# A change to a kernel

A Trainium2 kernel in raw Bass. Each change is traced through the code before it is run; then its result is given, and at the end why.

## The inputs

From the reference program:

~~~python
kernel_name = 'mk_conv_seq_d4_conv_nhwc768_r2_ee526c'
~~~

The reference program's inputs, by name, type and shape:

~~~text
x: float32 [2, 64, 64, 384]
L0_conv_w1: float32 [2, 8, 48, 48]
L0_conv_b1: float32 [2, 8, 48]
L0_conv_w2: float32 [2, 8, 48, 48]
L0_conv_b2: float32 [2, 8, 48]
L1_conv_ln1_g: float32 [384]
L1_conv_ln1_b: float32 [384]
L1_conv_ln2_g: float32 [384]
L1_conv_ln2_b: float32 [384]
L1_conv_w1: float32 [2, 8, 48, 48]
L1_conv_b1: float32 [2, 8, 48]
L1_conv_w2: float32 [2, 8, 48, 48]
L1_conv_b2: float32 [2, 8, 48]
L1_conv_mlp_w1: float32 [384, 1536]
L1_conv_mlp_b1: float32 [1536]
L1_conv_mlp_w2: float32 [1536, 384]
L1_conv_mlp_b2: float32 [384]
L2_conv_w1r: float32 [48, 48]
L2_conv_w1i: float32 [48, 48]
L2_conv_b1: float32 [48, 2]
L2_conv_w2r: float32 [48, 48]
L2_conv_w2i: float32 [48, 48]
L2_conv_b2: float32 [48, 2]
L3_conv_w1: float32 [8, 48, 48, 2]
L3_conv_b1: float32 [8, 48, 2]
L3_conv_w2: float32 [8, 48, 48, 2]
L3_conv_b2: float32 [8, 48, 2]
~~~

## The kernel

This version passes the check below. Parts that the changes do not touch are left out, as marked.

~~~python
from contextlib import ExitStack
import concourse.bass as bass
from concourse import mybir
ALU = mybir.AluOpType
ACT = mybir.ActivationFunctionType
F32 = mybir.dt.float32
F32R = mybir.dt.float32r
P = 128
BATCH, SIDE, CHANNELS = 2, 64, 384
BLOCKS, BLOCK = 8, 48
PAIR = 2 * BLOCK
PAIRS = CHANNELS // PAIR
HALF = SIDE // 2
# ... lines 14 to 24 left out
LAYERS = 4
SPAN = BATCH * HALF
CHAN = 8
CHUNKS = BLOCK // CHAN
TWINS = CHUNKS // 2
PIECES = ((0, 0), (0, 1), (1, 1), (1, 0))
ROWCHUNK = 8
ROWCHUNKS = SIDE // ROWCHUNK
PARTS = 4
PART_ROWS = SIDE // PARTS
COLS = 8
RING = CHUNKS
AHEAD = 3
STATS = PAIRS + 1
# ... lines 39 to 45 stand in the diff
W_COLS = BIAS + 1
MINUS = ROWS
READY_SECOND = MINUS + BLOCK
READY_BIAS = READY_SECOND + PAIR
W_ALL = READY_BIAS + 1
W_STEPS = 6
class Layer:
    def __init__(self, index, kh, forward, inverse, act, shrink, norm):
# ... lines 54 to 61 stand in the diff
        self.n = len(sizes)
        self.f1_at = [0, 3, 6] if self.full else [0, 1, 2]
        self.centre_at = [0, 0, 1, 2, 2, 3]
        self.f5_at = [2, 3, 4, 5, 6, 7] if self.full else [1, 1, 2, 2, 3, 3]
    def column(self, slot):
        if slot >= SPAN:
            return slot - SPAN, C_D2B
        return slot, C_D2A if slot < BATCH else C_D2
LAYER = [Layer(0, SIDE, 1.0, 1.0 / SIDE, ACT.Relu, True, False),
         Layer(1, HALF, 1.0 / SIDE, 1.0, ACT.Gelu, False, True),
         Layer(2, SIDE, 1.0 / SIDE, 1.0, ACT.Relu, True, False),
         Layer(3, SIDE, 1.0 / SIDE, 1.0, ACT.Relu, True, False)]
SEGMENTS = [(0, BLOCKS), (BLOCKS, 2 * BLOCKS), (2 * BLOCKS, 4 * BLOCKS)]
UNITS = LAYERS * PAIRS
def layer_of(g):
    return LAYER[g // BLOCKS]
# ... lines 78 to 97 stand in the diff
    return unit % 3 if unit < 2 * PAIRS else (unit - 2 * PAIRS) % 3
def uses_before(unit):
# ... lines 100 to 109 stand in the diff
    return sum(TWINS * (2 if leads(n) else 4) for n in range(g)) + k * (2 if leads(g) else 4)
def z_shared_before(g, k=0):
    return sum(2 * TWINS for n in range(g) if leads(n)) + (2 * k if leads(g) else 0)
def at_slot(order, t):
    return [k for k, slot in enumerate(order) if slot == t]
def iterate(engine, count, body):
    body(0, False)
    with engine.Fori(1, count - 1) as i:
        body(i, False)
    body(count - 1, True)
# ... lines 120 to 124 left out
def build(nc, x, consts, spectral, lncols, ln1, cols, w1, w2, b2, out):
    with ExitStack() as ctx:
        def sb(name, shape):
            return ctx.enter_context(nc.sbuf_tensor(name, shape, F32))
        def sbr(name, shape):
            return ctx.enter_context(nc.sbuf_tensor(name, shape, F32R))
        def sem(name):
            return ctx.enter_context(nc.semaphore(name))
        after = [nc.dram_tensor(f"after_{n}", (BATCH, SIDE * SIDE, CHANNELS), F32).ap() for n in range(4)]
        layer_in = [x, after[0], after[2], after[3]]
        layer_out = [after[0], after[1], after[3], out]
        const = sb("const", [P, C_COLS])
        lnrow = sb("lnrow", [P, 2, CHANNELS])
# ... lines 138 to 150 left out
        with ExitStack() as scope:
            def sb(name, shape, dtype=F32):
                return scope.enter_context(nc.sbuf_tensor(name, shape, dtype))
            xs.extend([sb("xs1", [P, SIDE, PAIR]), sb("xs2", [P, SIDE, PAIR])])
            with nc.sbuf_tensor("wraw", [P, WPART], F32) as wraw:
                pass
# ... lines 157 to 163 stand in the diff
            v = sb("v", [P, 2, SIDE, BLOCK])
            wstage = sb("wstage", [P, 2, 2, W_COLS])
            w = [sb(f"w{n}", [P, 2, W_ALL]) for n in range(2)]
        with ExitStack() as scope:
            def sb(name, shape, dtype=F32):
                return scope.enter_context(nc.sbuf_tensor(name, shape, dtype))
# ... lines 170 to 180 left out
            sb("rest2", [P, SIDE * STATS * 6 + RING * CHAN * SIDE - 2 * 4 * CHANNELS - KC * TOKENS])
            with nc.sbuf_tensor("w2raw", [P, KC * HIDDEN], F32) as w2raw:
                pass
            w2l = sb("w2l", [P, KC * HIDDEN], F32R)
            w2h = sb("w2h", [P, KC * HIDDEN], F32R)
            gl = sb("gl", [P, 4, TOKENS], F32R)
            xh = sb("xh", [P, 2, 4, CHANNELS])
            mth[0] = sb("mth0", [P, KC, TOKENS], F32R)
# ... lines 189 to 196 stand in the diff
        s_first, s_second, s_const, s_wts = sem("s_first"), sem("s_second"), sem("s_const"), sem("s_wts")
        x_loaded = [sem(f"x_loaded{n}") for n in range(3)]
        stored = [sem(f"stored{n}") for n in range(3)]
        x_first = sem("x_first")
        w_loaded, w_ready = [sem("w_loaded0"), sem("w_loaded1")], sem("w_ready")
        f1_done, f2_done, m1_done, m2_done = sem("f1_done"), sem("f2_done"), sem("m1_done"), sem("m2_done")
        f5_done, f6_done = sem("f5_done"), sem("f6_done")
# ... lines 204 to 212 stand in the diff
        w1_loaded, w1_low = sem("w1_loaded"), sem("w1_low")
        w2_loaded, w2_high, w2_low = sem("w2_loaded"), sem("w2_high"), sem("w2_low")
        m_loaded = [sem("m_loaded0"), sem("m_loaded1")]
        m_stored = [sem("m_stored0"), sem("m_stored1")]
        st2_done, mv2_ready, rs2_step, rstd2_ready = sem("st2_done"), sem("mv2_ready"), sem("rs2_step"), sem("rstd2_ready")
        xh_ready, skip_ready = sem("xh_ready"), sem("skip_ready")
        head_copied, tail_copied = sem("head_copied"), sem("tail_copied")
        turned, mt_ready, mt_high, mt_low = sem("turned"), sem("mt_ready"), sem("mt_high"), sem("mt_low")
        mm1_done, g_ready, g_high, g_low = sem("mm1_done"), sem("g_ready"), sem("g_high"), sem("g_low")
        mm2_done, om_ready = sem("mm2_done"), sem("om_ready")
        def basis(col, width=P):
            return const[:, col:col + width]
        ident = basis(C_ID)
# ... lines 226 to 230 left out
        def residual(g, first, rows):
            n = g % 2
            return xs[buffer_of(g // 2)][:, first:first + rows, n * BLOCK:(n + 1) * BLOCK]
        def spectrum_piece(g, k, j, a, banks):
            first = 2 * k * CHAN + j
            to = z[a * SIDE:(a + 1) * SIDE, g % 2, :, first:first + 2 * CHAN - 1:2]
            data = ps[j * SIDE:(j + 1) * SIDE, banks[0]:banks[1] + 1, :]
# ... lines 238 to 244 left out
        block = ctx.enter_context(nc.Block())
        @block.sync
        def _(sp):
            def load_weights(unit):
                layer, i = unit // PAIRS, unit % PAIRS
                if unit >= 2:
                    sp.wait_ge(w_ready, W_STEPS * (unit - 1))
# ... lines 252 to 254 left out
            def load_rows(unit, b, part, rows=PART_ROWS):
                first = part * PART_ROWS
                sp.dma_start(xs[buffer_of(unit)][b * SIDE:(b + 1) * SIDE, first:first + rows, :],
                             image(layer_in[unit // PAIRS], b, first, rows, unit)
                             ).then_inc(x_loaded[buffer_of(unit)], 16)
            def load_tile(r, n):
                for b in range(BATCH):
                    sp.dma_start(xm[b * SIDE:(b + 1) * SIDE, r], tile_view(after[1], b, n)).then_inc(m_loaded[r], 16)
            def load_unit(unit):
                for part in range(PARTS):
                    for b in range(BATCH):
# ... lines 266 to 272 stand in the diff
                                                         part * PART_ROWS:(part + 1) * PART_ROWS, :]
                                     ).then_inc(stored[buffer_of(unit)], 16)
                    if unit == 2 * PAIRS - 1 and part == 1:
                        sp.wait_ge(stored[buffer_of(unit)], LOADS * uses_before(unit) + 2 * 16 * BATCH)
                        load_tile(1, 1)
            def wait_stored(unit):
                sp.wait_ge(stored[buffer_of(unit)], LOADS * (uses_before(unit) + 1))
            def split_loads():
                for m in range(WPARTS):
                    if m:
                        sp.wait_ge(wpart_high, m)
                    sp.dma_start(wraw[:, :], w1[m // 2 * P:(m // 2 + 1) * P, m % 2 * WPART:(m % 2 + 1) * WPART]
                                 ).then_inc(wpart_loaded, 16)
            def units(first, last):
                load_weights(first + 2)
                for unit in range(first, last):
                    if unit == 2 * PAIRS - 1:
# ... lines 290 to 294 left out
                        sp.wait_ge(f2_done, groups_before(2 * BLOCKS))
# ... lines 296 to 300 left out
                    if unit == 2 * PAIRS - 3:
# ... lines 302 to 304 left out
                        sp.dma_start(b2row[:, :], b2.partition_broadcast(P)).then_inc(s_wts, 16)
                    elif unit + 3 < last:
                        wait_stored(unit)
                        if unit < PAIRS:
                            sp.wait_ge(st_done, SIDE * (unit + 1 if unit < PAIRS - 1 else STATS))
                        load_unit(unit + 3)
            def token_mlp_moves():
                wait_stored(2 * PAIRS - 1)
                def body(i, last):
                    for r in range(2):
                        if last and r == 1:
                            sp.wait_ge(m_stored[0], 16 * BATCH * TILES // 2)
                            sp.wait_ge(m_stored[1], 16 * BATCH * (TILES // 2 - 1))
# ... lines 318 to 320 left out
                        sp.wait_ge(om_ready, 4 * (r + 1) + i * 8)
# ... lines 322 to 327 left out
                sp.wait_ge(m_stored[1], 16 * BATCH * TILES // 2)
                sp.wait_ge(tail_copied, 1)
            sp.dma_start(const[:, 0:C_D2], consts[:, 0:C_D2]).then_inc(s_first, 16)
# ... lines 331 to 333 left out
            sp.dma_start(const[:, C_D2:C_ID], consts[:, C_D2:C_ID]).then_inc(s_second, 16)
# ... lines 335 to 338 left out
            sp.dma_start(const[:, C_ID:], consts[:, C_ID:]).then_inc(s_const, 16)
# ... lines 340 to 344 left out
            sp.dma_start(lncol[:, :, :], lncols).then_inc(s_wts, 16)
            sp.dma_start(colp[:, :], cols).then_inc(s_wts, 16)
# ... lines 347 to 355 left out
        def _(pe):
            def f1(g, k):
                L = layer_of(g)
                chunk = CHUNKS * g + 2 * k + 1
                if L.norm and g == BLOCKS:
                    pe.wait_ge(rows_ready, SIDE)
                elif L.norm:
                    pe.wait_ge(xn_ready, chunk - CHUNKS * (BLOCKS + 1) + 1)
                else:
                    pe.wait_ge(xt_ready, chunk + 1 - (CHUNKS * BLOCKS if L.index > 1 else 0))
                free = z_before(g, k - 1 if leads(g) and k == TWINS - 1 else k)
                shared = z_shared_before(g, k - 1 if k == TWINS - 1 else 0)
                if free:
                    pe.wait_ge(z_ready, free)
                if shared:
# ... lines 371 to 377 stand in the diff
                        rows = slice(b * SIDE, (b + 1) * SIDE)
                        for j in range(2):
                            mm = pe.matmul(ps[j * SIDE:(j + 1) * SIDE, banks[b], c * SPAN:(c + 1) * SPAN],
                                           xn[rows, slot, first + j, :], const[rows, C_D1:C_D1 + SPAN],
                                           start=True, stop=True)
                mm.then_inc(f1_done, 1)
            def f2(g, t):
                L = layer_of(g)
                if t == 0:
                    pe.wait_ge(z_ready, z_before(g + 1))
                    if leads(g):
                        pe.wait_ge(z_shared, z_shared_before(g + 1))
# ... lines 390 to 392 left out
                start, size = L.groups[t]
                for n in range(size):
                    slot, col = L.column(start + n)
                    for a in range(2):
                        mm = pe.matmul(ps[a * SIDE:a * SIDE + BLOCK, F2_BANK, n * L.kh:(n + 1) * L.kh],
                                       z[:, g % 2, slot, :], basis(col + a * SIDE, L.kh), start=True, stop=True)
                mm.then_inc(f2_done, 1)
            def m1(g, t):
                L = layer_of(g)
# ... lines 402 to 404 left out
                n = groups_before(g) + t
                pe.wait_ge(zf_ready, n + 1)
                width = L.groups[t][1] * L.kh
                for rows in (slice(0, SIDE), slice(SIDE, ROWS)):
                    mm = pe.matmul(ps[rows, M1_BANK, 0:width], w[unit % 2][0:MIX, g % 2, rows],
                                   zf[0:MIX, n % 2, 0:width], start=True, stop=True)
                mm.then_inc(m1_done, 1)
            def m2(g, t):
# ... lines 413 to 421 stand in the diff
                    for c in range(size):
                        col = READY_SECOND if start + c < SPAN else MINUS
                        for a in range(2):
                            for k in (0, HALF):
                                mm = pe.matmul(ps[a * SIDE + k:a * SIDE + k + HALF, bank, c * BLOCK:(c + 1) * BLOCK],
                                               h[0:ROWS, n % 2, c * SIDE + k:c * SIDE + k + HALF],
                                               mix[0:ROWS, g % 2, col + a * BLOCK:col + (a + 1) * BLOCK],
# ... lines 429 to 442 stand in the diff
                n = CHUNKS * g + k
# ... lines 444 to 462 stand in the diff
                if k == 0:
# ... lines 464 to 476 stand in the diff
                for g in range(first, last):
                    L = layer_of(g)
                    for t in range(L.n):
                        if t:
                            m1(g, t - 1)
                        elif g > first:
                            m1(g - 1, layer_of(g - 1).n - 1)
# ... lines 484 to 500 stand in the diff
                            f5(g - 1, k)
                        if t:
                            m2(g, t - 1)
                        elif g > first:
                            m2(g - 1, layer_of(g - 1).n - 1)
                g = last - 1
                m1(g, layer_of(g).n - 1)
                for k in range(L.first_rows, 4):
                    f6(g - 1, k)
                m2(g, layer_of(g).n - 1)
                f6(g - 1, 4)
# ... lines 512 to 517 left out
            def turn(r, i, k):
# ... lines 519 to 522 left out
                for j in range(4):
                    mm = pe.transpose(ps[:, TURN_BANKS[k % 2], j * P:(j + 1) * P],
                                      xh[:, r, j, k * P:(k + 1) * P], ident)
                mm.then_inc(turned, 1)
            def token_mlp():
                def first(r, i, n):
# ... lines 529 to 534 left out
                    for k in range(KC):
                        at = slice(k * HIDDEN + n * P, k * HIDDEN + (n + 1) * P)
                        for m, (a, b) in enumerate([(w1h, mth), (w1h, mtl), (w1l, mth)]):
                            mm = pe.matmul(ps[:, MM1_BANKS[n % 2], :], a[:, at], b[r][:, k, :],
                                           start=k == 0 and m == 0, stop=k == KC - 1 and m == 2)
                    mm.then_inc(mm1_done, 1)
                def second(r, i, n):
# ... lines 542 to 547 left out
                    for j in range(4):
                        part = slice(j * P, (j + 1) * P)
                        for m, (a, b) in enumerate([(gh, w2h), (gh, w2l), (gl, w2h)]):
                            mm = pe.matmul(ps[:, MM2_BANKS[j], 0:CHANNELS], a[:, n % 4, part], b[:, at],
                                           start=n == 0 and m == 0, stop=n == HC - 1 and m == 2)
                        if n == HC - 1:
                            mm.then_inc(mm2_done, 1)
# ... lines 555 to 575 left out
        def _(act):
            def f1(g, k, pieces):
                act.wait_ge(f1_done, TWINS * g + k + 1)
                banks = LEAD_BANKS[k] if leads(g) else F1_BANKS
                for j, a in pieces:
                    to, data = spectrum_piece(g, k, j, a, banks)
                    act.activation(to, data, ACT.Copy, scale=layer_of(g).forward).then_inc(z_ready, 1)
            def normalise_row(r):
                if r == 0:
                    act.wait_ge(f1_done, TWINS * BLOCKS)
                    act.wait_ge(x_loaded[buffer_of(PAIRS)], LOADS * (uses_before(PAIRS) + 1))
                if r % ROWCHUNK == 0:
                    act.wait_ge(rstd_ready, r // ROWCHUNK + 1)
                act.activation(xn[:, :, :, r], xs[buffer_of(PAIRS)][:, r, 0:BLOCK].rearrange("p (k c) -> p k c", c=CHAN),
                               ACT.Identity, scale=rstd[:, r:r + 1], bias=shift[:, r:r + 1]).then_inc(rows_ready, 1)
            def f2(g, t):
                L = layer_of(g)
# ... lines 593 to 595 left out
                to, data = zf[0:MIX, n % 2, 0:width], ps[0:MIX, F2_BANK, 0:width]
                if not L.norm:
                    act.activation(to, data, ACT.Copy).then_inc(zf_ready, 1)
                    return
                block = g - BLOCKS
                if g == BLOCKS and t == 0:
                    act.wait_ge(s_wts, 48)
                    act.wait_ge(col_ready, 1)
# ... lines 604 to 606 left out
                else:
                    done.then_inc(zf_part, 1)
                    act.wait_ge(zf_part, block + 1)
                    step = slice(0, BATCH * L.kh, L.kh)
                    act.activation(zf[0:BLOCK, n % 2, step], ps[0:BLOCK, F2_BANK, step], ACT.Identity,
                                   scale=lncol[0:BLOCK, 0, block:block + 1],
                                   bias=lncol[0:BLOCK, 1, block:block + 1]).then_inc(zf_ready, 1)
            def m1(g, t):
                L = layer_of(g)
                n = groups_before(g) + t
                act.wait_ge(m1_done, n + 1)
                width = L.groups[t][1] * L.kh
                act.activation(h[0:ROWS, n % 2, 0:width], ps[0:ROWS, M1_BANK, 0:width],
                               L.act, bias=w[g // 2 % 2][0:ROWS, g % 2, READY_BIAS:W_ALL]).then_inc(h_ready, 1)
# ... lines 621 to 633 stand in the diff
                    act.wait_ge(f6_done, ROWCHUNKS * (g - 1))
                act.activation(v[:, g % 2, :, k * CHAN:(k + 1) * CHAN],
                               ps[:, bank, :].rearrange("p (c h) -> p h c", h=SIDE), ACT.Copy,
                               scale=layer_of(g).inverse).then_inc(v_ready, 1)
            def split(m):
                act.wait_ge(wpart_loaded, 16 * (m + 1))
                act.activation(w1h[:, m * WPART:(m + 1) * WPART], wraw[:, :], ACT.Copy).then_inc(wpart_high, 1)
            def spectral(first, last):
                if LAYER[first // BLOCKS].norm:
# ... lines 643 to 646 left out
                for g in range(first, last):
                    L = layer_of(g)
# ... lines 649 to 697 left out
            def token_mlp():
                def first(r, i, n):
                    act.wait_ge(mm1_done, HC * r + n + 1 + i * (2 * HC))
                    wait_past(act, g_low, HC * r + n - 1 + i * (2 * HC))
                    act.activation(g[:, n % 2, :], ps[:, MM1_BANKS[n % 2], :], ACT.Gelu,
                                   bias=colp[:, n:n + 1]).then_inc(g_ready, 1)
                    act.wait_ge(g_ready, HC * r + n + 1 + i * (2 * HC))
                    act.activation(gh[:, n % 4, :], g[:, n % 2, :], ACT.Copy).then_inc(g_high, 1)
# ... lines 706 to 708 left out
                        if 0 <= t - TURN_AT < KC and following:
                            turn(*following, t - TURN_AT)
                def body(i, last):
                    tile(0, i, (1, i))
                    tile(1, i, None if last else (0, i + 1))
# ... lines 714 to 720 stand in the diff
                for n in range(HC // 2):
                    split_second(n)
                for k in range(KC):
                    turn(0, 0, k)
                for n in range(HC // 2, HC):
# ... lines 726 to 728 left out
                act.activation(xs[buffer_of(2 * PAIRS)][:, SIDE - 4:, :], om[:, 1, :, 0:PAIR],
                               ACT.Copy).then_inc(tail_copied, 1)
# ... lines 731 to 734 left out
        @block.vector
        def _(dve):
            def f1(g, k):
                dve.wait_ge(f1_done, TWINS * g + k + 1)
                for j, a in PIECES[2:4]:
                    to, data = spectrum_piece(g, k, j, a, LEAD_BANKS[k])
# ... lines 741 to 783 stand in the diff
                        data = xs[buffer_of(g // 2)][:, r, :]
                        if last:
                            data = data[:, g % 2 * BLOCK:(g % 2 + 1) * BLOCK]
                        dve.bn_stats(st[:, r, g - PAIRS + 1 if last else g // 2, :], data).then_inc(st_done, 1)
                    if g == BLOCKS - 1:
                        dve.wait_ge(st_done, (STATS - 1) * SIDE + (k + 1) * ROWCHUNK)
                        for r in range(k * ROWCHUNK, (k + 1) * ROWCHUNK):
                            dve.bn_aggr(mv[:, r, :], st[:, r].rearrange("p a b -> p (a b)")).then_inc(mv_ready, 1)
            def centre(n):
                g, k = BLOCKS + n // CHUNKS, n % CHUNKS
                unit = g // 2
                if n == CHUNKS:
                    dve.wait_ge(mv_ready, SIDE)
                    dve.wait_ge(rstd_ready, ROWCHUNKS)
# ... lines 798 to 801 left out
                to = xn[:, n % RING]
                mean = mv[:, :, 0].unsqueeze(1).to_broadcast([P, CHAN, SIDE])
                dve.tensor_tensor(to, channels(g, k), mean, ALU.subtract).then_inc(centred, 1)
                dve.wait_ge(centred, n - CHUNKS + 1)
                dve.tensor_tensor(to, to, rstd[:, :].unsqueeze(1).to_broadcast([P, CHAN, SIDE]),
                                  ALU.mult).then_inc(xn_ready, 1)
# ... lines 808 to 814 left out
            def spectral(first, last):
                norm = LAYER[first // BLOCKS].norm
                for k in range(TWINS):
                    f1(first, k)
                if norm:
                    for n in range(CHUNKS, CHUNKS + AHEAD):
                        centre(n)
                for g in range(first, last):
                    L = layer_of(g)
                    for t in range(L.n):
# ... lines 825 to 835 stand in the diff
                        if t:
                            m2(g, t - 1)
                        elif g > first:
                            m2(g - 1, layer_of(g - 1).n - 1)
                        if norm:
                            n = 2 * (L.n * (g - last + 2) + t) - L.n
# ... lines 842 to 844 left out
                g = last - 1
                for k in range(L.first_rows, 4):
                    f6(g - 1, k)
                m2(g, layer_of(g).n - 1)
# ... lines 849 to 865 left out
            def normalise(r, i):
                dve.wait_ge(mv2_ready, 4 * (r + 1) + i * 8)
                dve.wait_ge(rstd2_ready, r + 1 + i * 2)
                for j in range(4):
                    dve.tensor_scalar(xh[:, r, j, :], xm[:, r, j, :], mv2[:, r, j, 0:1], rstd2[:, r, j:j + 1],
                                      ALU.subtract, ALU.mult).then_inc(xh_ready, 1)
# ... lines 872 to 883 left out
            def token_mlp():
# ... lines 885 to 888 left out
                def results(r, i):
                    dve.wait_ge(skip_ready, r + 1 + i * 2)
                    wait_past(dve, m_stored[r], i * (16 * BATCH))
                    for j in range(4):
                        dve.wait_ge(mm2_done, 4 * r + j + 1 + i * 8)
                        dve.tensor_tensor(om[:, r, j, :], ps[:, MM2_BANKS[j], 0:CHANNELS], xm[:, r, j, :],
                                          ALU.add).then_inc(om_ready, 1)
# ... lines 896 to 914 left out
            dve.memset(ps[HALF:SIDE, F2_BANK, :], 0.0).then_inc(gap_clear, 1)
# ... lines 916 to 919 left out
            dve.memset(ps[HALF:SIDE, F2_BANK, :], 0.0).then_inc(gap_clear, 1)
            spectral(*SEGMENTS[2])
        @block.gpsimd
        def _(pool):
            pool.memset(power[:, :], -0.5).then_inc(rs_step, 1)
            pool.memset(eps[:, :], LN_EPS).then_inc(rs_step, 1)
            def weights(unit):
                gelu = LAYER[unit // PAIRS].act == ACT.Gelu
                pool.wait_ge(w_loaded[unit % 2], 16 * (unit // 2 + 1))
                if unit >= 2:
                    pool.wait_ge(m2_done, groups_before(2 * unit - 2))
                n = unit % 2
                imag = SECOND + BLOCK
                src, to = wstage[0:MIX, n], w[n][0:MIX]
                one, row = wstage[0:ROWS, n], w[n][0:ROWS]
                minus = const[0:MIX, C_SIGN:C_SIGN + 1].unsqueeze(1).to_broadcast([MIX, 2, SIDE])
                pool.tensor_tensor(to[:, :, 0:SIDE], src[:, :, 0:SIDE], minus, ALU.mult).then_inc(w_ready, 1)
                pool.tensor_copy(to[:, :, SIDE:ROWS], src[:, :, SIDE:ROWS]).then_inc(w_ready, 1)
                real = C_SIGN + (2 if gelu else 1)
                ready_imag = READY_SECOND + BLOCK
                pool.tensor_scalar(row[:, :, READY_SECOND:ready_imag], one[:, :, SECOND:imag], const[0:ROWS, real:real + 1], None,
                                   ALU.mult).then_inc(w_ready, 1)
                if gelu:
                    pool.tensor_scalar(row[:, :, ready_imag:READY_BIAS], one[:, :, imag:BIAS],
                                       const[0:ROWS, C_SIGN + 3:C_SIGN + 4], None, ALU.mult).then_inc(w_ready, 1)
                else:
                    pool.tensor_copy(row[:, :, ready_imag:READY_BIAS], one[:, :, imag:BIAS]).then_inc(w_ready, 1)
                pool.tensor_copy(row[:, :, READY_BIAS:W_ALL], one[:, :, BIAS:W_COLS]).then_inc(w_ready, 1)
                pool.tensor_scalar(row[:, :, MINUS:READY_SECOND], one[:, :, imag:BIAS], const[0:ROWS, C_SIGN + 4:C_SIGN + 5],
                                   None, ALU.mult).then_inc(w_ready, 1)
# ... lines 950 to 962 left out
            def keep(n):
                g, k = BLOCKS + n // CHUNKS, n % CHUNKS
                data, channel = channels(g, k), n * CHAN
                pool.wait_ge(f1_done, TWINS * BLOCKS + n // 2 + 1)
                scale = lnrow[:, 0, channel:channel + CHAN].unsqueeze(2).to_broadcast([P, CHAN, SIDE])
                pool.tensor_tensor(xn[:, n % RING], xn[:, n % RING], scale, ALU.mult).then_inc(gained, 1)
                pool.wait_ge(gained, n + 1)
                pool.tensor_tensor(data, data, xn[:, n % RING], ALU.add).then_inc(sum_ready, 1)
            def root(k):
                at = slice(k * ROWCHUNK, (k + 1) * ROWCHUNK)
                pool.wait_ge(mv_ready, (k + 1) * ROWCHUNK)
                pool.tensor_tensor(rstd[:, at], mv[:, at, 1], eps[:, :].to_broadcast([P, ROWCHUNK]), ALU.add).then_inc(rs_step, 1)
                pool.tensor_scalar(shift[:, at], mv[:, at, 0], -1.0, None, ALU.mult).then_inc(rs_step, 1)
                pool.wait_ge(rs_step, 4 + 3 * k)
                pool.tensor_tensor(rstd[:, at], rstd[:, at], power[:, :].to_broadcast([P, ROWCHUNK]), ALU.pow).then_inc(rs_step, 1)
                pool.wait_ge(rs_step, 5 + 3 * k)
                pool.tensor_tensor(shift[:, at], shift[:, at], rstd[:, at], ALU.mult).then_inc(rstd_ready, 1)
            def token_mlp():
                def root2(r, i):
                    pool.wait_ge(mv2_ready, 4 * (r + 1) + i * 8)
                    pool.tensor_tensor(rstd2[:, r, :], mv2[:, r, :, 1], eps[:, :].to_broadcast([P, 4]), ALU.add).then_inc(rs2_step, 1)
                    pool.wait_ge(rs2_step, r + 1 + i * 2)
                    pool.tensor_tensor(rstd2[:, r, :], rstd2[:, r, :], power[:, :].to_broadcast([P, 4]), ALU.pow).then_inc(rstd2_ready, 1)
                    pool.wait_ge(s_wts, 64)
                    pool.wait_ge(xh_ready, 4 * (r + 1) + i * 8)
                    pool.tensor_tensor(xm[:, r], xm[:, r], b2row[:, :].unsqueeze(1).to_broadcast([P, 4, CHANNELS]),
                                       ALU.add).then_inc(skip_ready, 1)
# ... lines 990 to 992 left out
            def spectral(first, last):
                for g in range(first, last):
                    for k in range(CHUNKS):
                        if layer_of(g).norm:
# ... lines 997 to 999 left out
                    if g % 2 and g > first + 1 and g + 1 < 4 * BLOCKS:
# ... lines 1001 to 1004 left out
                    if g == 1:
                        weights(1)
            spectral(*SEGMENTS[0])
            pool.wait_ge(s_wts, 48)
# ... lines 1009 to 1015 stand in the diff
            spectral(*SEGMENTS[1])
            weights(2 * PAIRS + 1)
            token_mlp()
            pool.wait_ge(om_ready, 4 * TILES)
            spectral(*SEGMENTS[2])
def host_constants():
    import numpy as np
    n, f = np.arange(SIDE), 2 * np.pi / SIDE
    half = np.arange(HALF)
    col = np.stack([np.cos(f * np.outer(n, half)), -np.sin(f * np.outer(n, half))], 1)
    col[:, 1, 0] = (-1.0) ** n
    d1 = np.tile(col.reshape(SIDE, SPAN), (BATCH, 1))
# ... lines 1028 to 1040 stand in the diff
    sign[ONE_ROW, 2:4] = 1 / ONE_GELU
    sign[:, 4] = -1
    return np.concatenate([d1, d2, d2a, d2b, sign, np.eye(P), d5, d5h, d6 / SIDE],
                          1).astype(np.float32)
def pack_spectral(w1, b1, w2, b2, one):
    import numpy as np
    t = np.zeros((BLOCKS, P, W_COLS), np.float32)
    for row in range(2):
        rows = slice(row * SIDE, row * SIDE + BLOCK)
        for to in range(2):
            t[:, rows, to * SIDE:to * SIDE + BLOCK] = w1[row ^ to]
            t[:, rows, SECOND + to * BLOCK:SECOND + (to + 1) * BLOCK] = w2[row ^ to]
# ... lines 1053 to 1059 left out
    for row in range(2):
# ... lines 1061 to 1098 left out
~~~

## The check

Each version is built for the chip and then run in the instruction-level simulator with its race detector on. The run must end, and the outputs must be finite and agree with the reference within bounds. A version can fail by a data race, a semaphore race, a deadlock, NaN or inf, wrong values, a read of memory that it has not written, or a refusal by the build. The simulator fills memory that was never written with NaN and refuses most reads of bytes that still belong to an earlier tile.

## Change 1, to the kernel above

~~~diff
--- before.py
+++ after.py
@@ -39,7 +39,7 @@
 SIGNS = 5
 C_D1 = 0
 C_D2, C_D2A, C_D2B, C_SIGN = [SPAN + P * n for n in range(4)]
-C_ID, C_D5, C_D5H, C_D6, C_COLS = [C_SIGN + SIGNS + P * n for n in range(5)]
+C_ID, C_D5, C_D5H, C_D6, C_COLS = [C_SIGN + SIGNS + P * n for n in (0, 1, 2, 4, 5)]
 ROWS = ONE_ROW + 1
 MIX = SIDE + BLOCK
 SECOND, BIAS = ROWS, ROWS + PAIR
@@ -54,8 +54,7 @@
         self.index, self.kh, self.forward, self.inverse = index, kh, forward, inverse
         self.act, self.shrink, self.norm = act, shrink, norm
         self.full = kh == SIDE
-        self.spread = 1 if self.full else BATCH
-        self.first_rows = 1 if self.full else 0
+        self.first_rows = 2 if self.full else 0
         sizes = [6, 8, 8, 8, 8, 8, 8, 6, 6] if self.full else [16] * 4
         starts = [sum(sizes[:n]) for n in range(len(sizes))]
         self.groups = list(zip(starts, sizes))
@@ -78,20 +77,17 @@
 def groups_before(g):
     return sum(LAYER[n // BLOCKS].n for n in range(g))
 GROUPS = [(g, t) for g in range(LAYERS * BLOCKS) for t in range(LAYER[g // BLOCKS].n)]
-def spread_of(count):
-    return sum(layer_of(g).spread for g, _ in GROUPS[:count])
-def imag_of(count):
-    return sum(BATCH for g, _ in GROUPS[:count] if layer_of(g).norm)
+def full_before(count):
+    return sum(layer_of(g).full for g, _ in GROUPS[:count])
+def norm_before(count):
+    return sum(layer_of(g).norm for g, _ in GROUPS[:count])
 def drains(g, k):
     last = [b for _, b in SEGMENTS if g < b][0]
     return g == last - 1 or g == last - 2 and k >= layer_of(g).first_rows
-ROW_CHUNKS = [(g, k) for g in range(LAYERS * BLOCKS) for k in range(ROWCHUNKS)]
-def row_bank(g, k):
-    return 1 if drains(g, k) and k % 2 else 0
 def rows_to_clear(g, k):
     n = ROWCHUNKS * g + k
-    earlier = [m for m in range(n) if row_bank(*ROW_CHUNKS[m]) == row_bank(g, k)]
-    return earlier[-1] + 1 if earlier else 0
+    before = (g, k - 1) if k else (g - 1, ROWCHUNKS - 1)
+    return n - 1 if drains(g, k) and drains(*before) else n
 def shrunk_before(g):
     return sum(LAYER[n // BLOCKS].n for n in range(g) if LAYER[n // BLOCKS].shrink)
 def buffer_of(unit):
@@ -100,10 +96,8 @@
     return sum(buffer_of(n) == buffer_of(unit) for n in range(unit))
 def rows_at(g, t):
     if not layer_of(g).full:
-        return [(g - 2, 2 * t), (g - 2, 2 * t + 1)]
-    if t == layer_of(g).n - 1:
-        return [(g - 1, 0)]
-    return [(g - 2, t + 1)] if t < ROWCHUNKS - 1 else []
+        return [(g - 2, 2 * t)]
+    return {0: [(g - 2, 2)], 1: [(g - 2, 4)], 4: [(g - 2, 6)], layer_of(g).n - 1: [(g - 1, 0)]}.get(t, [])
 def leads(g):
     return any(g == first for first, _ in SEGMENTS)
 def z_before(g, k=0):
@@ -157,7 +151,7 @@
             st = sb("st", [P, SIDE, STATS, 6])
             xn = sb("xn", [P, RING, CHAN, SIDE])
             z = sb("z", [P, 2, SPAN, BLOCK])
-            u = sb("u", [P, 2, BLOCK, SPAN + BATCH])
+            u = sb("u", [P, 2, BLOCK, BATCH, HALF + 1])
             zf = sb("zf", [P, 2, COLS * SIDE])
             h = sb("h", [P, 2, COLS * SIDE])
             clamp = sb("clamp", [P, COLS * BLOCK])
@@ -189,8 +183,8 @@
             mtl[0] = sb("mtl0", [P, KC, TOKENS], F32R)
             gh = sb("gh", [P, 4, TOKENS], F32R)
         ps = ctx.enter_context(nc.psum_tensor("ps", [P, 8, 512], F32))
-        F1_BANKS, M2_BANKS, F6_BANKS = (0, 1), (4, 7), (6, 0)
-        F2_BANK, M1_BANK, F5_BANK = 2, 3, 5
+        F1_BANKS, F6_BANKS = (0, 1), (6, 7)
+        F2_BANK, M1_BANK, M2_BANK, F5_BANK = 2, 3, 4, 5
         LAST_BANKS = (F5_BANK, M1_BANK)
         LEAD_BANKS = (F1_BANKS, (6, 7), F1_BANKS)
         TURN_BANKS, MM1_BANKS, MM2_BANKS = (6, 7), (4, 5), (0, 1, 2, 3)
@@ -204,9 +198,9 @@
         z_ready, zf_ready, h_ready = sem("z_ready"), sem("zf_ready"), sem("h_ready")
         clamped, u_ready, v_ready = sem("clamped"), sem("u_ready"), sem("v_ready")
         res_ready, gap_clear, u_clear = sem("res_ready"), sem("gap_clear"), sem("u_clear")
-        u_imag, z_shared = sem("u_imag"), sem("z_shared")
+        u_copied, u_mean, z_shared = sem("u_copied"), sem("u_mean"), sem("z_shared")
         centred, xn_ready, rows_ready, sum_ready = sem("centred"), sem("xn_ready"), sem("rows_ready"), sem("sum_ready")
-        gained, zf_part, u_part, col_ready = sem("gained"), sem("zf_part"), sem("u_part"), sem("col_ready")
+        gained, zf_part, col_ready = sem("gained"), sem("zf_part"), sem("col_ready")
         xt_ready = sem("xt_ready")
         st_done, mv_ready, rs_step, rstd_ready = sem("st_done"), sem("mv_ready"), sem("rs_step"), sem("rstd_ready")
         wpart_loaded, wpart_high = sem("wpart_loaded"), sem("wpart_high")
@@ -266,7 +260,7 @@
                         load_rows(unit, b, part)
             def store_unit(unit):
                 for part in range(PARTS):
-                    sp.wait_ge(res_ready, ROWCHUNKS * (2 * unit + 1) + PART_ROWS // ROWCHUNK * (part + 1))
+                    sp.wait_ge(res_ready, BATCH * (ROWCHUNKS * (2 * unit + 1) + PART_ROWS // ROWCHUNK * (part + 1)))
                     for b in range(BATCH):
                         sp.dma_start(image(layer_out[unit // PAIRS], b, part * PART_ROWS, PART_ROWS, unit),
                                      xs[buffer_of(unit)][b * SIDE:(b + 1) * SIDE,
@@ -371,7 +365,7 @@
                     pe.wait_ge(z_shared, shared)
                 banks = LEAD_BANKS[k] if leads(g) else F1_BANKS
                 if leads(g) and g and k == 1:
-                    pe.wait_ge(res_ready, ROWCHUNKS * g)
+                    pe.wait_ge(res_ready, BATCH * ROWCHUNKS * g)
                 for c in range(CHAN):
                     slot, first = (chunk - 1 + c // (CHAN // 2)) % RING, c % (CHAN // 2) * 2
                     for b in range(BATCH):
@@ -413,9 +407,11 @@
                 L = layer_of(g)
                 n = groups_before(g) + t
                 pe.wait_ge(h_ready, n + 1)
-                if n >= 2:
-                    pe.wait_ge(u_ready, spread_of(n - 1))
-                bank = M2_BANKS[n % 2]
+                if n and layer_of(GROUPS[n - 1][0]).full:
+                    pe.wait_ge(u_ready, full_before(n))
+                elif n:
+                    pe.wait_ge(u_copied, norm_before(n))
+                bank = M2_BANK
                 mix = w[g // 2 % 2]
                 start, size = L.groups[t]
                 if L.full:
@@ -429,14 +425,13 @@
                                                start=True, stop=True)
                     mm.then_inc(m2_done, 1)
                     return
-                if imag_of(n - 1):
-                    pe.wait_ge(u_imag, imag_of(n - 1))
                 for q in range(size // BATCH):
-                    for a in range(2):
-                        col = READY_SECOND + a * BLOCK
-                        mm = pe.matmul(ps[a * SIDE:(a + 1) * SIDE, bank, q * BLOCK:(q + 1) * BLOCK],
-                                       h[0:ROWS, n % 2, q * SIDE:(q + 1) * SIDE],
-                                       mix[0:ROWS, g % 2, col:col + BLOCK], start=True, stop=True)
+                    for b in range(BATCH):
+                        for a in range(2):
+                            col, to = READY_SECOND + a * BLOCK, b * SIDE + a * HALF
+                            mm = pe.matmul(ps[to:to + HALF, bank, q * BLOCK:(q + 1) * BLOCK],
+                                           h[0:ROWS, n % 2, (q * BATCH + b) * HALF:(q * BATCH + b + 1) * HALF],
+                                           mix[0:ROWS, g % 2, col:col + BLOCK], start=True, stop=True)
                 mm.then_inc(m2_done, 1)
             def f5(g, k, bank=F5_BANK, reuse=1):
                 L = layer_of(g)
@@ -444,19 +439,23 @@
                 if k == 0:
                     if g == 0:
                         pe.wait_ge(s_const, 16)
-                    pe.wait_ge(u_ready, spread_of(groups_before(g + 1)))
-                    if L.norm:
-                        pe.wait_ge(u_imag, imag_of(groups_before(g + 1)))
+                    if L.full:
+                        pe.wait_ge(u_ready, full_before(groups_before(g + 1)))
+                    else:
+                        pe.wait_ge(u_copied, norm_before(groups_before(g + 1)))
+                        pe.wait_ge(u_mean, BATCH * (g - BLOCKS + 1))
                     if L.norm and g % BLOCKS < 2:
                         pe.wait_ge(u_clear, 2)
                 if n >= reuse:
                     pe.wait_ge(v_ready, n + 1 - reuse)
                 for c in range(CHAN):
-                    for a in range(2):
-                        mm = pe.matmul(ps[a * SIDE:(a + 1) * SIDE, bank, c * SIDE:(c + 1) * SIDE],
-                                       u[:, g % 2, k * CHAN + c, BATCH * a:BATCH * a + SPAN],
-                                       basis((C_D5 if L.full else C_D5H) + a * SIDE, SIDE),
-                                       start=True, stop=True)
+                    for b in range(BATCH):
+                        for a in range(2):
+                            to = b * SIDE + a * HALF
+                            mm = pe.matmul(ps[to:to + HALF, bank, c * SIDE:(c + 1) * SIDE],
+                                           u[:, g % 2, k * CHAN + c, b if L.full else 0, a:a + HALF],
+                                           basis(C_D5 + a * SIDE if L.full else C_D5H + (b * 2 + a) * SIDE, SIDE),
+                                           start=True, stop=True)
                 mm.then_inc(f5_done, 1)
             def f6(g, k):
                 n = ROWCHUNKS * g + k
@@ -464,13 +463,23 @@
                     pe.wait_ge(v_ready, CHUNKS * (g + 1))
                 clear = rows_to_clear(g, k)
                 if clear:
-                    pe.wait_ge(res_ready, clear)
-                rows = slice(k * ROWCHUNK, (k + 1) * ROWCHUNK)
-                for a in range(2):
-                    mm = pe.matmul(ps[a * SIDE:(a + 1) * SIDE, F6_BANKS[row_bank(g, k)], 0:ROWCHUNK * BLOCK],
-                                   basis(C_D6 + a * SIDE, SIDE), v[:, g % 2, rows, :].rearrange("p h c -> p (h c)"),
-                                   start=True, stop=True)
-                mm.then_inc(f6_done, 1)
+                    pe.wait_ge(res_ready, BATCH * clear)
+                if drains(g, k):
+                    rows = slice(k * ROWCHUNK, (k + 1) * ROWCHUNK)
+                    for b in range(BATCH):
+                        mm = pe.matmul(ps[b * SIDE:(b + 1) * SIDE, F6_BANKS[k % 2], 0:ROWCHUNK * BLOCK],
+                                       basis(C_D6 + b * SIDE, SIDE), v[:, g % 2, rows, :].rearrange("p h c -> p (h c)"),
+                                       start=True, stop=True)
+                    mm.then_inc(f6_done, 1)
+                    return
+                for c in range(2):
+                    rows = slice((k + c) * ROWCHUNK, (k + c + 1) * ROWCHUNK)
+                    for b in range(BATCH):
+                        mine = slice(b * SIDE, (b + 1) * SIDE)
+                        mm = pe.matmul(ps[c * SIDE:(c + 1) * SIDE, F6_BANKS[b], 0:ROWCHUNK * BLOCK],
+                                       const[mine, C_D6 + b * SIDE:C_D6 + (b + 1) * SIDE],
+                                       v[mine, g % 2, rows, :].rearrange("p h c -> p (h c)"), start=True, stop=True)
+                mm.then_inc(f6_done, 2)
             def spectral(first, last):
                 for k in range(TWINS):
                     f1(first, k)
@@ -484,17 +493,17 @@
                         rows = [r for r in rows_at(g, t) if r[0] >= first]
                         ahead = at_slot(L.f1_at, t) if g + 1 < last else []
                         behind = at_slot(L.f5_at, t) if g > first else []
-                        for r in rows[0:1]:
-                            f6(*r)
                         f2(g, t)
                         if L.full:
+                            for r in rows:
+                                f6(*r)
                             for k in ahead:
                                 f1(g + 1, k)
                         for k in behind[0:1]:
                             f5(g - 1, k)
-                        for r in rows[1:]:
-                            f6(*r)
                         if not L.full:
+                            for r in rows:
+                                f6(*r)
                             for k in ahead:
                                 f1(g + 1, k)
                         for k in behind[1:]:
@@ -621,13 +630,10 @@
             def m2(g, t):
                 L = layer_of(g)
                 act.wait_ge(m2_done, groups_before(g) + t + 1)
-                bank = M2_BANKS[(groups_before(g) + t) % 2]
-                start, size = L.groups[t]
-                for b in range(BATCH):
-                    part = slice(SIDE + b * HALF, SIDE + (b + 1) * HALF)
-                    act.activation(u[HALF:SIDE, g % 2, :, start + b:start + size:BATCH],
-                                   ps[part, bank, 0:size // BATCH * BLOCK].rearrange("p (s c) -> p c s", c=BLOCK),
-                                   ACT.Copy).then_inc(u_imag, 1)
+                start, size = (n // BATCH for n in L.groups[t])
+                act.activation(u[:, g % 2, :, 0, start:start + size],
+                               ps[:, M2_BANK, 0:size * BLOCK].rearrange("p (s c) -> p c s", c=BLOCK),
+                               ACT.Copy).then_inc(u_copied, 1)
             def f5(g, k, bank=F5_BANK):
                 act.wait_ge(f5_done, CHUNKS * g + k + 1)
                 if k == 0 and g >= 2:
@@ -714,7 +720,7 @@
                 def split_second(n):
                     at = slice(n * CHANNELS, (n + 1) * CHANNELS)
                     act.activation(w2h[:, at], w2raw[:, at], ACT.Copy).then_inc(w2_high, 1)
-                act.wait_ge(res_ready, ROWCHUNKS * (2 * BLOCKS - 1) + 1)
+                act.wait_ge(res_ready, BATCH * (ROWCHUNKS * (2 * BLOCKS - 1) + 1))
                 act.activation(xm[:, 0, :, CHANNELS - PAIR:], xs[buffer_of(2 * PAIRS - 1)][:, 0:4, :],
                                ACT.Copy).then_inc(head_copied, 1)
                 act.wait_ge(w2_loaded, 16)
@@ -741,43 +747,52 @@
                     dve.tensor_scalar(to, data, layer_of(g).forward, None, ALU.mult).then_inc(z_shared, 1)
             def m2(g, t):
                 L = layer_of(g)
-                dve.wait_ge(m2_done, groups_before(g) + t + 1)
-                bank = M2_BANKS[(groups_before(g) + t) % 2]
                 start, size = L.groups[t]
                 if L.full:
-                    part, data = clamp[:, 0:size * BLOCK], ps[:, bank, 0:size * BLOCK]
+                    dve.wait_ge(m2_done, groups_before(g) + t + 1)
+                    part, data = clamp[:, 0:size * BLOCK], ps[:, M2_BANK, 0:size * BLOCK]
                     if groups_before(g) + t:
-                        dve.wait_ge(u_ready, spread_of(groups_before(g) + t))
+                        dve.wait_ge(u_ready, full_before(groups_before(g) + t))
                     dve.tensor_scalar(part, data, LAMBDA, -LAMBDA, ALU.min, ALU.max).then_inc(clamped, 1)
                     dve.wait_ge(clamped, shrunk_before(g) + t + 1)
-                    whole, limited = (d.rearrange("p (s c) -> p c s", c=BLOCK) for d in (data, part))
-                    dve.tensor_tensor(u[:, g % 2, :, start:start + size], whole, limited,
+                    whole, limited = (d.rearrange("p (k b c) -> p c b k", b=BATCH, c=BLOCK) for d in (data, part))
+                    first = start // BATCH
+                    dve.tensor_tensor(u[:, g % 2, :, :, first:first + size // BATCH], whole, limited,
                                       ALU.subtract).then_inc(u_ready, 1)
-                    return
-                for b in range(BATCH):
-                    data = ps[b * HALF:(b + 1) * HALF, bank, 0:size // BATCH * BLOCK]
-                    dve.tensor_copy(u[0:HALF, g % 2, :, start + b:start + size:BATCH],
-                                    data.rearrange("p (s c) -> p c s", c=BLOCK)).then_inc(u_ready if t else u_part, 1)
-                if t == 0:
+                elif t == 1:
                     block = g - BLOCKS
                     if block == 0:
                         dve.wait_ge(s_wts, 48)
-                    dve.wait_ge(u_part, BATCH * (block + 1))
-                    mean = u[0:1, g % 2, :, 0:BATCH]
-                    offset = lnrow[0:1, 1, block * BLOCK:(block + 1) * BLOCK].unsqueeze(2).to_broadcast([1, BLOCK, BATCH])
-                    dve.scalar_tensor_tensor(mean, offset, float(SIDE), mean, ALU.mult, ALU.add).then_inc(u_ready, BATCH)
+                    dve.wait_ge(u_copied, norm_before(groups_before(g) + 1))
+                    for b in range(BATCH):
+                        row = slice(b * SIDE, b * SIDE + 1)
+                        mean = u[row, g % 2, :, 0, 0]
+                        dve.scalar_tensor_tensor(mean, lnrow[row, 1, block * BLOCK:(block + 1) * BLOCK], float(SIDE), mean,
+                                                 ALU.mult, ALU.add).then_inc(u_mean, 1)
             def f6(g, k):
                 n = ROWCHUNKS * g + k
                 L = layer_of(g)
                 if L.norm and k == 0:
                     dve.wait_ge(sum_ready, CHUNKS * (g - BLOCKS + 1))
-                dve.wait_ge(f6_done, n + 1)
-                to = residual(g, k * ROWCHUNK, ROWCHUNK)
-                dve.tensor_tensor(to, ps[:, F6_BANKS[row_bank(g, k)], 0:ROWCHUNK * BLOCK].rearrange("p (h c) -> p h c", c=BLOCK),
-                                  to, ALU.add).then_inc(res_ready, 1)
+                if drains(g, k):
+                    dve.wait_ge(f6_done, n + 1)
+                    to = residual(g, k * ROWCHUNK, ROWCHUNK)
+                    data = ps[:, F6_BANKS[k % 2], 0:ROWCHUNK * BLOCK].rearrange("p (h c) -> p h c", c=BLOCK)
+                    dve.tensor_tensor(to, data, to, ALU.add).then_inc(res_ready, BATCH)
+                    statistics_of(g, k)
+                    return
+                dve.wait_ge(f6_done, n + 2)
+                for c in range(2):
+                    for b in range(BATCH):
+                        to = residual(g, (k + c) * ROWCHUNK, ROWCHUNK)[b * SIDE:(b + 1) * SIDE]
+                        data = ps[c * SIDE:(c + 1) * SIDE, F6_BANKS[b], 0:ROWCHUNK * BLOCK]
+                        dve.tensor_tensor(to, data.rearrange("p (h c) -> p h c", c=BLOCK), to, ALU.add).then_inc(res_ready, 1)
+                for c in range(2):
+                    statistics_of(g, k + c)
+            def statistics_of(g, k):
                 last = g >= BLOCKS - 2
-                if L.index == 0 and (g % 2 or last):
-                    dve.wait_ge(res_ready, n + 1)
+                if layer_of(g).index == 0 and (g % 2 or last):
+                    dve.wait_ge(res_ready, BATCH * (ROWCHUNKS * g + k + 1))
                     if g == 1 and k == 0:
                         dve.wait_ge(wpart_high, WPARTS)
                     for r in range(k * ROWCHUNK, (k + 1) * ROWCHUNK):
@@ -825,11 +840,9 @@
                         rows = [r for r in rows_at(g, t) if r[0] >= first]
                         ahead = [CHUNKS * (g + 1 - first) + k + AHEAD for k in at_slot(L.centre_at, t)] if norm else []
                         ahead = [n for n in ahead if n < CHUNKS * (last - first)]
-                        for r in rows[0:1]:
-                            f6(*r)
                         for n in ahead[0:1]:
                             centre(n)
-                        for r in rows[1:]:
+                        for r in rows:
                             f6(*r)
                         for n in ahead[1:]:
                             centre(n)
@@ -1009,7 +1022,7 @@
             pool.tensor_scalar(lncol[:, 1, :], lncol[:, 1, :], float(SIDE), None, ALU.mult).then_inc(col_ready, 1)
             pool.wait_ge(f5_done, CHUNKS * BLOCKS)
             for n in range(2):
-                pool.memset(u[0:SIDE, n, :, SPAN:], 0.0).then_inc(u_clear, 1)
+                pool.memset(u[:, n, :, 0, HALF:], 0.0).then_inc(u_clear, 1)
             for k in range(ROWCHUNKS):
                 root(k)
             weights(PAIRS + 1)
@@ -1028,13 +1041,13 @@
     inv = 2 * col.transpose(1, 2, 0)
     inv[:, 0] /= 2
     inv[1] = np.roll(inv[1], -1, 0)
-    d6 = np.einsum("akw,bd->akbdw", inv, np.eye(BATCH)).reshape(P, P)
+    d6 = np.einsum("akw,bd->bakdw", inv, np.eye(BATCH)).reshape(P, P)
     c, s = np.cos(f * np.outer(n, n)), np.sin(f * np.outer(n, n))
     o = np.zeros((SIDE, SIDE))
     d2 = np.block([[c, -s], [s, c]])
     d2a, d2b = np.block([[c, -s], [o, o]]), np.block([[o, o], [c, -s]])
     d5 = np.block([[c, s], [-s, c]])
-    d5h = np.concatenate([d5[0:HALF], d5[SIDE:SIDE + HALF], np.zeros((SIDE, P))], 0)
+    d5h = np.kron(np.eye(BATCH), np.concatenate([d5[0:HALF], d5[SIDE:SIDE + HALF]], 0))
     sign = np.ones((P, SIGNS))
     sign[SIDE:SIDE + BLOCK, 0] = -1
     sign[SIDE:SIDE + BLOCK, 1:3] = -1
~~~

### Trace

1. Hunks in order.
- Constants: `C_ID..C_COLS` at offsets 0,1,2,4,5 times P, so D5H becomes 256 wide.
- `first_rows` becomes 2; `spread` goes. `full_before` and `norm_before` replace the old counters; `rows_to_clear` is rewritten.
- `rows_at` now gives row pairs.
- `u` becomes [P,2,48,2,33].
- `F6_BANKS=(6,7)`; `M2_BANK=4` alone.
- Semaphores: `u_copied`, `u_mean` in, `u_imag`, `u_part` out.
- `res_ready` waits are scaled by BATCH in `store_unit`, `f1` and the head copy.
- PE `m2`, `f5`, `f6` get new output partitions; PE spectral order moves.
- ACT `m2` copies all 128 partitions; DVE `m2`, `f6` and statistics are rewritten, and DVE order moves.
- Pool clears `u[:, n, :, 0, HALF:]`; host `d6` is permuted, and `d5h` becomes `np.kron(np.eye(BATCH), ...)`.

2. Constants. `d5h = np.kron(np.eye(BATCH), ...)` is 128x256, columns 2P to 4P after `C_ID`; `d6` follows at 4P and ends at 5P. The concatenation order matches. `const` grows by 512 B per partition, while `u` keeps 2·48·66 elements. No total can be formed from what is printed.

3. Full `m2` into `u`. Group starts are 0, 6, 14, ..., 54, 60, with sizes 6, 8, ..., 6, 6; all are even. The first group goes to frequencies 0..2, a middle one (start 30) to 15..18, the last (60) to 30..32, inside 33. A slot is frequency·2 + batch, so `"p (k b c) -> p c b k"` matches destination [c,b,k]. Each operand has three free dims beyond partitions; the Trainium skill's three-3-D form for tensor_tensor covers that, as later dims are element steps and the partition is separate.

4. Half `m2`. Groups of 16 slots; h columns `(q*BATCH + b)*HALF` select one slot of 32 rows. Output partitions `b*SIDE + a*HALF` are 0, 32, 64, 96, columns up to 8·48=384, all 128 partitions written. ACT copies frequencies 0..7, 8..15, 16..23, 24..31 into `u[..., 0, ...]`. Is frequency 32 left unwritten or stale? `pool.memset(u[:, n, :, 0, HALF:], 0.0)` runs after `f5_done` 48 and `f5` waits `u_clear` 2. Later half blocks never overwrite that column.

5. The mean. DVE at t=1 waits `u_copied` ≥ `norm_before(groups_before(g) + 1)`: 1 for g=8, 5 for g=9, 29 for g=15, which is the t=0 copy. It updates rows 0 and 64, real part at ky=0 of each batch, frequency 0. Both SBUF inputs start in the same quadrant. `f5` waits `BATCH * (g - BLOCKS + 1)`, exactly the two increments per block.

6. `f5`. Full: lhsT `u[..., b, a:a+HALF]`, 32 columns, basis `C_D5 + a*SIDE`, to partition (b,a,k). Half: u rows are (b,re/im,ky), basis column `(b*2+a)*64` lies in the kron block of b; the other batch meets zeros against finite values. `d6` in order `bakdw` has rows (b,a,k), agreeing with v.

7. One M2 bank. For n=1, PE waits `u_ready` ≥ 1; at n=72 the previous group is full, so 72; at n=73, `u_copied` ≥ 1; at n=104, `u_copied` ≥ 32. `u_ready` now rises once per full group, from DVE only. Could this deadlock? PE's `m2(g,t-1)` needs the evacuation of t-2. DVE does that at the end of its iteration t-1, before its iteration t. ACT's spectral loop is left out; only its `m2` body is visible.

8. Paired `f6`. For batch b it contracts rows b·64..b·64+63 and writes bank `F6_BANKS[b]` at partitions c·64. Could two row tiles share a bank, which the Trainium skill warns collides? Batch 0 always goes to bank 6 and batch 1 to bank 7, so they never do. DVE reads `ps[c*SIDE:...]` with the residual at b·64; one input is PSUM and one SBUF, so neither the two-PSUM-input rule nor the different-quadrant SBUF rule is hit.

9. Does every row run once? Half: t=0..3 give k=0,2,4,6. Full: (g-1,0) at t=8, then (g-2,2), (g-2,4), (g-2,6) at t=0,1,4. At the segment end (last-2,0) covers 0 and 1, not draining since k<2; the tail begins at `L.first_rows`=2, one row at a time. `drains` is true there. Part of the drain loop is left out.

10. Counts of `f6`. A pair gives `f6_done` 2 and DVE waits n+2; four additions give `res_ready` 4. A drained row gives 1 and BATCH. `rows_to_clear`: a pair waits for all n rows. At (last-2,2) the previous row was paired, so n. At k=3, n-1 covers rows 0 and 1, the last users of bank 7. At (last-1,0), n-1 covers (last-2,6), the last user of bank 6. For g=0,k=0 it is 0.

11. Waits on rows. `store_unit` for unit 0, part 0 waits 2·(8+2)=20, the second row chunk of g=1. The head copy waits 2·121. The lead f1 in banks 6,7 waits 16·g, all earlier rows. Before paired f6 reuses the lead banks, `f2` at t=0 waits all of `z_ready` and `z_shared`.

12. v reuse. ACT's f5(g) waits `ROWCHUNKS*(g-1)`. It runs in loop g+1; f6(g-2,6) is issued in loop g at t=4 (full) or t=3 (half). That value is reached. For f6(g-1,0) at t=8, the last f5 came at t=7.

13. Moved order in half blocks. DVE now runs one `centre` before f6. At t=1 the PE's f1 needs ring chunk +3, centred at t=0; at t=2 it needs +5, centred at t=1. Does `centre` wait on something behind PE's f6? The slot it overwrites belongs to f1(g), issued a loop earlier. Its remaining wait lines are left out.

14. Bank 7 after segment 1: the turns use (6,7), and the last DVE read of bank 7 is f6(15,7). `xh` is written by DVE's `normalise`, which stands after its spectral work in a FIFO queue. The turn's own wait lines are left out. mm1 bank 4: f5(15,0) waited for every `u_copied` earlier in PE order.

15. u reuse. ACT's copy for g+2 waits `m2_done`, which PE issues after f5(g); matmuls complete in order, and f5(g) waited for `u_mean`. So no read or mean update is overtaken.

16. Statistics. For a pair, `statistics_of(g, k+c)` waits `BATCH*(8g+k+c+1)`, already incremented by that pair. `st` slots 0..2 for g=1,3,5, then 3 and 4, giving 64·5 in total, as before.

17. No fault was followed through. The riskiest access is paired f6 into banks 6 and 7, closed by `pe.wait_ge(res_ready, BATCH * clear)` and by one bank per row tile. Remaining doubt: unseen drain and ACT lines and 512 more bytes of SBUF. The forecast is a pass.

Verdict before the run: it passes the check (chance of passing: 83 in 100).

### Result

The version passed the check. It also gave the right result on a Trainium2 chip.

## Why change 1 passed

A near version failed with a data race:

~~~text
PsumBankConflict: PSUM bank conflict (core 0): PE WRITE(ps) and the earlier DVE READ(ps) both use PSUM bank 6, partitions 64-95, and nothing orders them: the earlier instruction is DVE instruction #860 and engine PE is only synchronized with DVE instructions through #859.
Prior Instruction I-29653 : DVE TensorTensor out=[dt.float32@xs0_set+5424:[[6144, 64], [96, 8], [1, 48]]] in=[dt.float32@ps_set+265216:[[4096, 64], [1, 384]], dt.float32@xs0_set+5424:[[6144, 64], [96, 8], [1, 48]]] op=AluOpType.add  update:S[res_ready]++1
[cut]
~~~

From that version to this one:

~~~diff
--- before.py
+++ after.py
@@ -87,6 +87,6 @@
 def rows_to_clear(g, k):
     n = ROWCHUNKS * g + k
-    two_banks = k and drains(g, k - 1) or not k and drains(g, k)
-    return n - 1 if two_banks else n
+    before = (g, k - 1) if k else (g - 1, ROWCHUNKS - 1)
+    return n - 1 if drains(g, k) and drains(*before) else n
 def shrunk_before(g):
     return sum(LAYER[n // BLOCKS].n for n in range(g) if LAYER[n // BLOCKS].shrink)
~~~

The change could most easily have broken where paired rows give way to drained rows. It holds through `before = (g, k - 1) if k else (g - 1, ROWCHUNKS - 1)` and `return n - 1 if drains(g, k) and drains(*before) else n`. The relaxed count is safe only when both neighbours drain, alternating banks by `F6_BANKS[k % 2]`.

In the half segment `first_rows` is 0, so `drains(14, 0)` is true while the row before, (13, 7), belongs to a pair. There n = 112. The near version's `not k and drains(g, k)` returned 111, a wait for 222. The pair f6(13, 6) raises `res_ready` from 220 to 224 in the order c, then b, so 222 comes before the add for c=1, b=0. That add reads bank 6 from partition 64, which the drained matmul of (14, 0) rewrites.

The message names exactly this read. Ps offset 265216 = 64·4096 + 6·512 is partition 64, bank 6. `xs0_set+5424` = 56·96 + 48 is row 56 of an odd block, and unit 6 uses buffer 0. PE was synchronised only through #859, one add too early.

This version returns 112, so the wait is 224 and every add of the pair is done. The deciding rule comes from the message: an unordered PE write and DVE read of one PSUM bank. The Trainium skill's PSUM page likewise has two engines on one bank and quadrant collide.

The trace in hindsight. No step traced the place that decides it. Step 9 is false for the half segment: "(last-2,0) covers 0 and 1, not draining since k<2; the tail begins at `L.first_rows`=2". There `first_rows` is 0, so (14, 0) drains singly and the tail begins at 0. Step 10 therefore checked only (last-2, 2) as the change from pairs to single rows. Its "At (last-2,2) the previous row was paired, so n" is false for the half segment too: (14, 1) drains singly, so the count at (14, 2) is n-1. At (14, 0) the count is n = 112, a wait for 224, which is what keeps it right. Step 17 did name the `res_ready` wait on banks 6 and 7 as the riskiest, without this case.

The result settles step 2's open space total and step 17's doubt about unseen drain and ACT lines. Steps 7, 9, 13 and 14 leaned partly on left-out lines. Step 13's "The slot it overwrites belongs to f1(g), issued a loop earlier" holds only for the `centre` calls at t=0 and 1. At t=2 and 3 the ring slot was read by f1(g+1), issued at t=0 and 1 of the same loop, which is still earlier in PE order.

To carry over. When a change pairs iterations but leaves a single-step drain that alternates PSUM banks, evaluate the wait count at each change from paired to single work, for every layer type's own value of `first_rows`.
